# A change to a kernel

A Trainium2 kernel in raw Bass. Each change is traced through the code before it is run; then its result is given, and at the end why.

## The inputs

From the reference program:

~~~python
kernel_name = 'mk_gnn_resnorm_d1_gnn_r16_9d0d69'
_drawn_inputs = setup_inputs
def setup_inputs(seed: int=0):
    np.random.seed(seed)
    _w = jnp.asarray
    def _rec_inputs():
        import jax
        import jax.numpy as jnp
        _gk = jax.random.key(seed)
        x = -0.0003713 + 1 * jax.random.normal(jax.random.fold_in(_gk, 1), (6250, 256), jnp.float32)
        src = jax.random.randint(jax.random.fold_in(_gk, 2), (100000,), 0, 6250, jnp.int32)
        dst = jax.random.randint(jax.random.fold_in(_gk, 3), (100000,), 0, 6250, jnp.int32)
        _o = jnp.argsort(dst, stable=True)
        src = src[_o]
        dst = dst[_o]
        return (x, src, dst)
    x, src, dst = _rec_inputs()
    def _L0_gnn_setup():
        import jax, jax.numpy as jnp
        import numpy as np
        N_NODES = 3125
        def _gcn_layer(h_in, W, b, src, dst, norm_edge, n_nodes):
            h = h_in @ W
            msg = h[src] * norm_edge[:, None]
            agg = jax.ops.segment_sum(msg, dst, num_segments=n_nodes)
            return agg + b
        key = jax.random.key(seed)
        ks = jax.random.split(key, 8)
        n, c_in, c_out = (N_NODES, 256, 256)
        hid = 2 * c_out
        E = 50000
        x = jax.random.normal(ks[0], (n, c_in), dtype=jnp.float32)
        edge_index = jax.random.randint(ks[1], (2, E), 0, n, dtype=jnp.int64)
        def glorot(k, fan_in, fan_out):
            s = jnp.sqrt(6.0 / (fan_in + fan_out)).astype(jnp.float32)
            return jax.random.uniform(k, (fan_in, fan_out), jnp.float32, -s, s)
        return {'x': x, 'edge_index': edge_index, 'W1': glorot(ks[2], c_in, hid), 'b1': jnp.zeros((hid,), jnp.float32), 'W2': glorot(ks[3], hid, hid), 'b2': jnp.zeros((hid,), jnp.float32), 'W3': glorot(ks[4], hid, c_out), 'b3': jnp.zeros((c_out,), jnp.float32)}
    _L0_gnn_all = _L0_gnn_setup()
    _L0_gnn_in = {k: v for k, v in _L0_gnn_all.items() if k in ('W1', 'b1', 'W2', 'b2', 'W3', 'b3')}
    del _L0_gnn_all
    return {'x': x, 'src': src, 'dst': dst, 'L0_gnn_W1': _L0_gnn_in['W1'], 'L0_gnn_b1': _L0_gnn_in['b1'], 'L0_gnn_W2': _L0_gnn_in['W2'], 'L0_gnn_b2': _L0_gnn_in['b2'], 'L0_gnn_W3': _L0_gnn_in['W3'], 'L0_gnn_b3': _L0_gnn_in['b3']}
def setup_inputs(seed=0):
    import zlib
    import numpy as np
    out = dict(_drawn_inputs(seed))
    spreads = {'L0_gnn_b1': (0.0, 0.267), 'L0_gnn_b2': (0.0, 0.1), 'L0_gnn_b3': (0.0, 0.1)}
    factors = {'L0_gnn_W1': 8.0}
    for name, (base, spread) in spreads.items():
        noise = np.random.default_rng([zlib.crc32(name.encode()), seed]).standard_normal(out[name].shape)
        drawn = base * np.exp(spread * noise) if base else spread * noise
        out[name] = jnp.asarray(drawn.astype(out[name].dtype))
    for name, factor in factors.items():
        out[name] = (out[name] * factor).astype(out[name].dtype)
    return out
~~~

## The kernel

This version passes the check below. Parts that the changes do not touch are left out, as marked.

~~~python
from contextlib import ExitStack
import concourse.bass as bass
from concourse import mybir
from concourse.alu_op_type import AluOpType as ALU
F32 = mybir.dt.float32
BF16 = mybir.dt.bfloat16
U8 = mybir.dt.uint8
F32R = mybir.dt.float32r
I32 = mybir.dt.int32
ACT = mybir.ActivationFunctionType
AX = mybir.AxisListType
P = 128
SLOTS = 18
FRONT = 9
# ... lines 15 to 18 left out
ORDER = [*range(0, SURE - 1), *range(SURE, SLOTS), SURE - 1]
HOT_DVE = 32
HOT_ACT = 4
HALF = 64
SIDE = 4
# ... lines 24 to 28 left out
QUAD = 4
PARTS = 3
NONE = 255
PAIRS = 8
PIECES = [(0, 13), (13, 25), (25, 37), (37, 49)]
LN_EPS = 1e-5
def gnn_program(nc, x, src, dst, W1, b1, W2, b2, W3, b3, out):
    N, C = x.shape
# ... lines 37 to 42 left out
    COLS = RA * P
# ... lines 44 to 48 left out
    KC, KH = C // P, HID // P
# ... lines 50 to 54 left out
    CHUNKS = DENSE * P // (P * QUAD)
    SPAN = P * QUAD // HALF
    PER_HALF = HALF // QUAD
    QUADS = T * QUAD
# ... lines 59 to 70 left out
    assert COLS > CH + 1 and 2 * PAIRS == PER_HALF and 2 * CHUNKS <= 2 * PAIRS and CHUNKS * P <= COLS
# ... lines 72 to 79 left out
    with ctx:
        def sb(name, shape, dt=F32):
            return ctx.enter_context(nc.sbuf_tensor(name, shape, dt))
        def sem(name):
            return ctx.enter_context(nc.semaphore(name))
# ... lines 85 to 105 left out
        key_i = raw[:, 2:3, :, :].rearrange("p i a b -> p (i a b)")[:, 0:CHUNKS * P].rearrange("p (c e) -> p c e", e=P)
        key_f = key_i.bitcast(F32)
        srcT = sb("srcT", [P, COLS], I32)
        dstT = sb("dstT", [P, COLS], I32)
        lo = sb("lo", [P, COLS], BF16)
        hi = sb("hi", [P, COLS], BF16)
        with nc.sbuf_tensor("rows_r", [P, SLOTS * HID], F32R) as rows_r:
            pass
        rows_flat = sb("rows", [P, SLOTS * HID])
        RING = PIECES[0][1]
        ring = [rows_r[:, SLOTS * C + b * RING * P:SLOTS * C + (b + 1) * RING * P].rearrange("p (h d) -> p h d", d=P) for b in range(2)]
        assert SLOTS * C + 2 * RING * P <= SLOTS * HID and all(hi_h - lo_h <= RING for lo_h, hi_h in PIECES)
        rows = rows_flat[:, :].rearrange("p (k w) -> p k w", w=HID)
        rows_of = [rows, rows, rows_flat[:, 0:SLOTS * C].rearrange("p (k w) -> p k w", w=C)]
        post = sb("post", [P, 2 * HID])
        src_f = post[:, 0:COLS]
        rows_parts = rows.bitcast(BF16)[:, :, 0:PARTS * C]
        sel = sb("sel", [P, SLOTS, P])
        sel_parts = sel[:, :, :].bitcast(BF16)[:, :, 0:P]
        src_wide = rows[:, :, C:C + P].bitcast(I32)
        is_here = rows[:, :, C + P:C + 2 * P]
        steps = sel[:, :, :].rearrange("p a b -> p (a b)")[:, 0:HALVES * SIDE // 2].bitcast(BF16).rearrange(
            "p (j c) -> p j c", j=HALVES)
        with nc.sbuf_tensor("pairs_r", [P, 2, T, C], F32R) as pairs_r:
            pass
        big = sb("big", [P, 2 * T * C])
        parts = big[:, 0:T * PARTS * C // 2].bitcast(BF16).rearrange("p (t i c) -> p t i c", t=T, i=PARTS)
        xs = big[:, 0:T * C].rearrange("p (t c) -> p t c", c=C)
        whole = xs
        low_r, high_r = pairs_r[:, 0, :, :], pairs_r[:, 1, :, :]
        made_tiles = big[:, T * PARTS * C // 2:].bitcast(BF16)
        assert 2 * T * C - T * PARTS * C // 2 == T * P
        making_bytes = [made_tiles[:, b * T * P:(b + 1) * T * P].bitcast(U8)[:, 0:T * P].rearrange("p (h d) -> p h d", d=P)
                        for b in range(2)]
        making = [made_tiles[:, b * T * P:(b + 1) * T * P].rearrange("p (h d) -> p h d", d=P) for b in range(2)]
        HOT_WORDS = (HALF + HALVES) * HOT_DVE // 2
        works = made_tiles[:, :].bitcast(F32)
        work = [works[:, i * HOT_WORDS:(i + 1) * HOT_WORDS] for i in range(2)]
        ASIDE = 5
        x_aside = works[:, T * P - ASIDE * C:T * P].rearrange("p (t c) -> p t c", c=C)
# ... lines 146 to 153 stand in the diff
        mask_i = end_mask.bitcast(I32)
        hot_v = [w.bitcast(BF16).rearrange("p (k j c) -> p k j c", j=HALF + HALVES, c=SIDE) for w in work]
        dst_f = work[0][:, 0:COLS]
        lo_i = work[0][:, COLS:2 * COLS].bitcast(I32)
        hi_i = work[1][:, 0:COLS].bitcast(I32)
        viol = big[:, T * C:T * C + COLS]
        before = big[:, T * C + COLS:T * C + COLS + (T + 1) * RA].rearrange("p (t a) -> p t a", a=RA)
        in_tile = work[1][:, 0:SLOTS * T].rearrange("p (k t) -> p k t", t=T)
        of_tile = work[1][:, SLOTS * T:2 * SLOTS * T].rearrange("p (k t) -> p k t", t=T)
        late_hot = work[1][:, 0:P * SLOTS // 2].bitcast(BF16).rearrange(
            "p (k j) -> p k j", j=P)
        first_hot = work[0][:, 0:P * SLOTS // 2].bitcast(BF16).rearrange(
            "p (k j) -> p k j", j=P)
        few = sb("few", [P, P], I32)
        late_ids = sb("late_ids", [P, P], I32)
        j_ids = sb("j_ids", [P, QUADS], I32)
        row_i = sb("row_i", [P, 1], I32)
        row_f = sb("row_f", [P, 1])
        ident = sb("ident", [P, P])
        upper = sb("upper", [HALF, P])
        ones = sb("ones", [P, P])
        zeros = sb("zeros", [P, P], BF16)
# ... lines 176 to 181 stand in the diff
        first_f = sb("first_f", [P, 2, CHUNKS])
        first_i = sb("first_i", [P, CHUNKS], I32)
        fill = sb("fill", [P, CHUNKS])
        fill_i = sb("fill_i", [P, CHUNKS], I32)
        over = sb("over", [P, CHUNKS])
        key_rows = sb("key_rows", [P, CHUNKS], I32)
        bits = sb("bits", [P, len(SHIFTS), CHUNKS], I32)
        root = sb("root", [P, T])
        dinv = sb("dinv", [P, T])
        place = sb("place", [SLOTS, P], I32)
        tile_i = sb("tile_i", [P, SLOTS], I32)
        src_dinv = sb("src_dinv", [P, SLOTS])
        ends = sb("ends", [P, RA])
        firsts = sb("firsts", [P, T + 1])
        counts = sb("counts", [P, T + 3])
        ctl = sb("ctl", [1, T + 3])
        moved = sb("moved", [1, T])
        odd = sb("odd", [1, 2, T])
        bad = sb("bad", [1, 4])
        base_i = sb("base_i", [1, T + 1], I32)
        need_i = sb("need_i", [1, T], I32)
        slot0_i = sb("slot0_i", [1, T + 1], I32)
        general_i = sb("general_i", [1, 1], I32)
        keep = sb("keep", [P, SLOTS], I32)
        above = sb("above", [P, 2, SLOTS], I32)
        early_src = sb("early_src", [P, SLOTS], I32)
        early_dst = sb("early_dst", [P, SLOTS], I32)
        late = sb("late", [P, P])
        b1T = sb("b1T", [P, KH])
        b2T = sb("b2T", [P, KH])
        b3b = sb("b3b", [P, C])
        eps = sb("eps", [P, 1])
        idx = sb("idx", [P, 2, SLOTS], I32)
        acc = sb("acc", [P, HID])
        agg, aggT = post[:, 0:HID], post[:, HID:2 * HID]
        agg_1, aggT_1 = agg[:, C:2 * C], aggT[:, C:2 * C]
        hT = sb("hT", [P, HID])
        made = sb("made", [P, HID])
        res = sb("res", [P, C])
        res_d, y3_d = agg[:, C:2 * C], aggT[:, 0:C]
        y1, y2, y3 = hT[:, 0:C], hT[:, C:2 * C], aggT[:, C:2 * C]
        stats = sb("stats", [P, 6])
        mv = sb("mv", [P, 2])
        sd = sb("sd", [P, 1])
        rstd = sb("rstd", [P, 1])
        ps_acc = ctx.enter_context(nc.psum_tensor("ps_acc", [P, HID], F32))
        ps_T = ctx.enter_context(nc.psum_tensor("ps_T", [P, HID], F32))
        ps_h = ctx.enter_context(nc.psum_tensor("ps_h", [P, 512], F32))
        ps_o = ctx.enter_context(nc.psum_tensor("ps_o", [P, HID], F32))
        ps_e = [ctx.enter_context(nc.psum_tensor(f"ps_e{i}", [P, 512], F32)) for i in range(2)]
        ps_d = ctx.enter_context(nc.psum_tensor("ps_d", [P, 512], F32))
# ... lines 233 to 239 stand in the diff
        ps_dense_1 = ps_d[:, 0:C]
        ps_sums = [ps_acc, ps_d]
        ps_dense = [ps_T[:, :], ps_h[:, :]]
        cleared = sem("cleared")
        dst_in = sem("dst_in")
        next_in = sem("next_in")
        src_in = sem("src_in")
        dst_float = sem("dst_float")
        src_float = sem("src_float")
        src_turned = sem("src_turned")
        src_kept = sem("src_kept")
        split_i = sem("split_i")
        split_done = sem("split_done")
        steps_done = sem("steps_done")
        away_done = sem("away_done")
        ones_done = sem("ones_done")
        weights_in = sem("weights_in")
        x_in = sem("x_in")
        iota_done = sem("iota_done")
        ident_done = sem("ident_done")
        dve = sem("dve")
        edge_turned = sem("edge_turned")
        edge_kept = sem("edge_kept")
        hot_made_v = sem("hot_made_v")
        hot_made_a = sem("hot_made_a")
        hot_used = sem("hot_used")
        deg_done = sem("deg_done")
        counts_done = sem("counts_done")
        counts_in = sem("counts_in")
        root_done = sem("root_done")
        control_done = sem("control_done")
        dinv_done = sem("dinv_done")
        wide_in = sem("wide_in")
        place_done = sem("place_done")
        place_out = sem("place_out")
        here_done = sem("here_done")
        src_dinv_spread = sem("src_dinv_spread")
        src_dinv_done = sem("src_dinv_done")
        front_scaled = sem("front_scaled")
# ... lines 279 to 322 left out
        hots_ready = sem("hots_ready")
# ... lines 324 to 380 left out
        def _(sp):
# ... lines 382 to 411 left out
            sp.dma_start(src_wide, places.rearrange("(a k) p -> a k p", a=1).broadcast_to([P, SLOTS, P])).then_inc(wide_in, 16)
# ... lines 413 to 582 left out
        def _(pool):
            nc.gpsimd.iota(few[:, :], pattern=[[1, P]], base=0, channel_multiplier=0).then_inc(iota_done, 1)
# ... lines 585 to 587 left out
            nc.gpsimd.iota(j_ids[:, :], pattern=[[1, T], [HALF, QUAD]], base=0, channel_multiplier=0).then_inc(iota_done, 1)
# ... lines 589 to 596 left out
            nc.gpsimd.tensor_scalar(is_here, src_wide, row_f[:, 0:1], None, ALU.is_equal).then_inc(here_done, 1)
# ... lines 598 to 695 left out
        def _(v_):
            v = nc.vector
            done = [0]
            def step(ins):
                done[0] += 1
                ins.then_inc(dve, 1)
                v_.wait_ge(dve, done[0])
# ... lines 703 to 710 left out
            step(v.tensor_copy(row_f[:, :], row_i[:, :]))
            v.tensor_scalar(ident[:, :], few[:, :], row_f[:, 0:1], None, ALU.is_equal).then_inc(ident_done, 1)
            v.tensor_scalar(upper[:, :], few[0:HALF, :], float(HALF), row_f[0:HALF, 0:1], ALU.subtract, ALU.is_equal)
            step(v.tensor_copy(steps_f[:, :], few[:, :]))
            v_.wait_ge(iota_done, 3)
            step(v.tensor_scalar(before_mask, mask_i, 0, None, ALU.is_gt))
            v.tensor_scalar(end_mask, mask_i, -QUAD, None, ALU.is_gt).then_inc(masks_done, 1)
            v.tensor_copy(steps[:, :, :], steps_f[:, 0:HALVES].unsqueeze(2).broadcast_to([P, HALVES, SIDE])).then_inc(steps_done, 1)
            v_.wait_ge(dst_in, 16 * 3)
            v.tensor_copy(dst_f, raw_dst[:, :, :].rearrange("p a b -> p (a b)")).then_inc(dst_float, 1)
            for a in range(RA):
                v_.wait_ge(edge_turned, a + 1)
                v.tensor_copy(dstT[:, a * P:(a + 1) * P], ps_e[a % 2][:, 0:P]).then_inc(edge_kept, 1)
            v_.wait_ge(edge_kept, RA)
            v.tensor_scalar(lo_i, dstT[:, :], HALF - 1, None, ALU.bitwise_and).then_inc(split_i, 1)
            step(v.tensor_scalar(hi_i, dstT[:, :], HALF.bit_length() - 1, None, ALU.arith_shift_right))
            v.tensor_copy(hi[:, :], hi_i).then_inc(split_done, 1)
# ... lines 728 to 731 left out
            with v_.Fori(0, HSTEPS) as i:
                for b in range(2):
                    v_.wait_ge(hot_used, 2 * i + b + 1)
                    c0 = (2 * i + b) * HOT
                    def aside(of, wide):
                        return of[:, bass.ds(c0, HOT_DVE)].rearrange("p (k c) -> p k c", c=SIDE).unsqueeze(2).broadcast_to(
                            [P, HOT_DVE // SIDE, wide, SIDE])
                    v.tensor_tensor(hot_v[b][:, :, 0:HALF, :],
                                    steps[:, 0:HALF, :].unsqueeze(1).broadcast_to([P, HOT_DVE // SIDE, HALF, SIDE]),
                                    aside(lo, HALF), ALU.is_equal)
                    v.tensor_tensor(hot_v[b][:, :, HALF:, :],
                                    steps[:, :, :].unsqueeze(1).broadcast_to([P, HOT_DVE // SIDE, HALVES, SIDE]),
                                    aside(hi, HALVES), ALU.is_equal).then_inc(hot_made_v, 1)
            v_.wait_ge(next_in, 16 * 3)
            v.tensor_scalar(firsts[:, :], few[:, 0:T + 1], float(P), None, ALU.mult)
            step(v.tensor_copy(ends[:, :], raw_next[:, :, P - 2]))
            step(v.tensor_tensor(before, ends[:, :].unsqueeze(1).broadcast_to([P, T + 1, RA]),
                                 firsts[:, :].unsqueeze(2).broadcast_to([P, T + 1, RA]), ALU.is_lt))
            v.tensor_reduce(counts[:, 0:T + 1], before, AX.X, ALU.add)
            step(v.tensor_tensor(viol, raw_dst[:, :, :].rearrange("p a b -> p (a b)"),
# ... lines 752 to 756 left out
            step(v.tensor_copy(in_half[:, :], ps_d[0:HALF, 0:HALVES]))
# ... lines 758 to 767 left out
            for g in range(XSTEPS):
                if X_BY[g][0] == 0:
                    t0 = g * XG
                    v.tensor_tensor(xs[:, t0:t0 + XG, :], xs[:, t0:t0 + XG, :],
                                    dinv[:, t0:t0 + XG].unsqueeze(2).broadcast_to([P, XG, C]),
                                    ALU.mult).then_inc(x_scaled[0], 1)
            v_.wait_ge(firsts_done, 1)
            step(v.tensor_copy(first_f[:, 0, :], ps_acc[:, 0:CHUNKS]))
            step(v.tensor_scalar(first_i[:, :], first_f[:, 0, :], float(P), None, ALU.add))
            v.tensor_scalar(key_rows[:, :], first_i[:, :], 7, None, ALU.arith_shift_right)
            for i, far in enumerate(SHIFTS):
                ins = v.tensor_scalar(bits[:, i, :], first_i[:, :], far, None, ALU.bitwise_and)
            ins.then_inc(key_rows_done, 1)
            def indices(base, of):
                v.tensor_copy(idx[:, of, :], srcT[:, bass.ds(base, SLOTS)]).then_inc(idx_ready, 1)
            def prepare(n, t, base, part, to=sel):
                if not isinstance(n, int) or n > 0:
                    if part == 0:
                        v_.wait_ge(slots_used, n * USED - 1)
                    else:
                        v_.wait_ge(window_done, n)
                k = part * FRONT
                v.scalar_tensor_tensor(to[:, k:k + FRONT, :],
                                       numbers.unsqueeze(1).broadcast_to([P, FRONT, P]),
                                       firsts[:, bass.ds(t, 1)],
                                       dstT[:, bass.ds(base + k, FRONT)].unsqueeze(2).broadcast_to([P, FRONT, P]),
                                       ALU.add, ALU.is_equal).then_inc((front_ready, back_ready)[part], 1)
            v.tensor_scalar(tile_i[:, :], srcT[:, 0:SLOTS], P.bit_length() - 1, None, ALU.arith_shift_right)
            step(v.memset(src_dinv[:, :], 0.0))
            step(v.tensor_tensor(in_tile, few[:, 0:T].unsqueeze(1).broadcast_to([P, SLOTS, T]),
                                 tile_i[:, :].unsqueeze(2).broadcast_to([P, SLOTS, T]), ALU.is_equal))
            v_.wait_ge(src_dinv_spread, 1)
            for part, ps in enumerate((ps_h, ps_o)):
                ks = slice(part * FRONT, part * FRONT + FRONT)
                ins = v.tensor_tensor(of_tile[:, ks, :], ps[:, 0:FRONT * T].rearrange("p (k t) -> p k t", t=T),
                                      in_tile[:, ks, :], ALU.mult)
            step(ins)
            v.tensor_reduce(src_dinv[:, :], of_tile, AX.X, ALU.add).then_inc(src_dinv_done, 1)
            v_.wait_ge(src_dinv_done, 1)
            for g, group in enumerate(GROUPS):
                if group[0] < FRONT:
                    v_.wait_ge(landed[g], 16 * len(group))
            v.tensor_tensor(rows[:, 0:FRONT, 0:C], rows[:, 0:FRONT, 0:C],
                            src_dinv[:, 0:FRONT].unsqueeze(2).broadcast_to([P, FRONT, C]), ALU.mult).then_inc(front_scaled, 1)
            v_.wait_ge(firsts_done, 2)
            step(v.tensor_copy(first_f[:, 1, :], ps_T[:, 0:CHUNKS]))
            step(v.tensor_tensor(fill[:, :], first_f[:, 1, :], first_f[:, 0, :], ALU.subtract))
            v.tensor_copy(fill_i[:, :], fill[:, :])
            step(v.tensor_scalar(over[:, :], fill[:, :], float(P), None, ALU.is_gt))
            v.tensor_reduce(counts[:, T + 2:T + 3], over[:, :], AX.X, ALU.add).then_inc(counts_in, 1)
            v_.wait_ge(iota_done, 5)
# ... lines 819 to 825 stand in the diff
            step(v.tensor_tensor(moved[:, :], ctl[:, 1:T + 1], ctl[:, 0:T], ALU.subtract))
            v.tensor_scalar(odd[:, 0, :], moved[:, :], float(STAY), None, ALU.is_lt)
            step(v.tensor_scalar(odd[:, 1, :], moved[:, :], float(SLOTS - 1), None, ALU.is_gt))
            step(v.tensor_reduce(bad[:, 0:1], odd[:, :, :].rearrange("p a b -> p (a b)"), AX.X, ALU.add))
            step(v.tensor_tensor(bad[:, 1:2], bad[:, 0:1], ctl[:, T + 1:T + 2], ALU.add))
            step(v.tensor_tensor(bad[:, 2:3], bad[:, 1:2], ctl[:, T + 2:T + 3], ALU.add))
            step(v.tensor_scalar(bad[:, 3:4], bad[:, 2:3], 0.0, None, ALU.is_gt))
            v.tensor_copy(general_i[:, :], bad[:, 3:4])
            v.tensor_copy(base_i[:, :], ctl[:, 0:T + 1])
            v.tensor_copy(need_i[:, 1:T], moved[:, 1:T])
            v.memset(need_i[:, 0:1], 99)
            v.tensor_copy(slot0_i[:, 1:T + 1], moved[:, :])
            v.memset(slot0_i[:, 0:1], 0).then_inc(control_done, 1)
            v_.wait_ge(control_done, 1)
            prepare(0, 0, 0, 1)
            def early_and_late():
                v.tensor_tensor(late_hot, late_ids[:, :].unsqueeze(1).broadcast_to([P, SLOTS, P]),
                                srcT[:, 0:SLOTS].unsqueeze(2).broadcast_to([P, SLOTS, P]), ALU.is_equal)
                v.tensor_tensor(first_hot, few[:, :].unsqueeze(1).broadcast_to([P, SLOTS, P]),
                                dstT[:, 0:SLOTS].unsqueeze(2).broadcast_to([P, SLOTS, P]), ALU.is_equal).then_inc(late_made, 1)
                v.tensor_scalar(keep[:, :], srcT[:, 0:SLOTS], LATE, None, ALU.is_lt)
                step(v.tensor_scalar(above[:, 0, :], dstT[:, 0:SLOTS], 1, None, ALU.add))
                v.tensor_tensor(early_src[:, :], srcT[:, 0:SLOTS], keep[:, :], ALU.mult)
                step(v.tensor_tensor(above[:, 1, :], above[:, 0, :], keep[:, :], ALU.mult))
                step(v.tensor_scalar(early_dst[:, :], above[:, 1, :], 1, None, ALU.subtract))
            def prepare_early(n, part, to=sel):
                if part == 0:
                    v_.wait_ge(slots_used, n * USED - 1)
                else:
                    v_.wait_ge(window_done, n)
                k = part * FRONT
                v.tensor_tensor(to[:, k:k + FRONT, :], numbers.unsqueeze(1).broadcast_to([P, FRONT, P]),
                                early_dst[:, k:k + FRONT].unsqueeze(2).broadcast_to([P, FRONT, P]),
                                ALU.is_equal).then_inc((front_ready, back_ready)[part], 1)
            def take_sum(phase, n, tile, first, ps=ps_acc):
                v_.wait_ge(window_done, n + 1)
                if first:
                    v_.wait_ge(own_in, 16 * (tile + 1))
                w = WIDTH[phase]
# ... lines 865 to 882 left out
                normalize(acc[:, 0:C], t, b3b[:, :], acc_used, used_to, res[:, :], res_in, t, seq, y3[:, :], y3_free, y_ready)
            def finish_dense(g, d):
                j, into, seq = DENSE_OF * g + d, d % 2, of_dense(g, d)
                v_.wait_ge(dense_piece, len(PIECES) * (j + 1))
                v.scalar_tensor_tensor(y1[:, :], ps_dense[into][:, 0:C], dinv[:, bass.ds(GATHER + j, 1)], b3b[:, :], ALU.mult, ALU.add).then_inc(y_d_scaled, 1)
                v_.wait_ge(y_d_scaled, j + 1)
                normalize(ps_dense[into][:, C:2 * C], GATHER + j, y1[:, :], dense_taken, j + 3, res_d, res_d_in, j, seq, y3_d, y3_d_free, y_d_ready)
            def add_self(q, j, of):
                v_.wait_ge(pair_kept, 2 * PAIRS * (q + 1) + 2)
                its = (making_bytes if q >= DENSE_1 else making)[of][:, GATHER + j, :]
                v.tensor_tensor(its, its, ident[:, :], ALU.add).then_inc(self_added, 1)
            def split_x(units):
                for t, n, aside in units:
                    whole = x_aside[:, t:t + n, :] if aside else xs[:, t:t + n, :]
                    top, mid, low = (parts[:, t:t + n, i, :] for i in range(PARTS))
                    step(v.tensor_copy(top, whole))
                    step(v.scalar_tensor_tensor(ps_x[:, 0:n, :], whole, 1.0, top, ALU.mult, ALU.subtract))
                    step(v.tensor_copy(mid, ps_x[:, 0:n, :]))
                    step(v.tensor_tensor(low, ps_x[:, 0:n, :], mid, ALU.subtract))
                    v_.sem_inc(x_split, 1)
            def take_apart(turn, t, n):
                its = whole[:, bass.ds(t, n), :]
                v.tensor_copy(high_r[:, bass.ds(t, n), :], its).then_inc(highs_ready, 1)
                v_.wait_ge(highs_ready, turn + 1)
                v.tensor_tensor(low_r[:, bass.ds(t, n), :], its, high_r[:, bass.ds(t, n), :], ALU.subtract).then_inc(pairs_ready, 1)
            def shift_words():
                v_.wait_ge(kw_in, 16 * CHUNKS)
                for i, far in enumerate(SHIFTS):
                    n = P + far - 1
                    step(v.copy_predicated(kw[:, :, 0:n], bits[:, i, :].unsqueeze(2).broadcast_to([P, CHUNKS, n]),
                                           kw[:, :, far:far + n]))
            def make_keys():
                few_c = few[:, :].unsqueeze(1).broadcast_to([P, CHUNKS, P])
                fill_c = fill_i[:, :].unsqueeze(2).broadcast_to([P, CHUNKS, P])
                v.tensor_scalar(key_i, kw[:, :, 0:P], 7, NONE, ALU.arith_shift_right, ALU.bitwise_and)
                step(v.tensor_tensor(kw[:, :, P:2 * P], few_c, fill_c, ALU.is_ge))
                step(v.scalar_tensor_tensor(key_f, kw[:, :, P:2 * P], float(NONE), key_i, ALU.mult, ALU.max))
                step(v.tensor_scalar(kw[:, :, 0:P], kw[:, :, 0:P], P - 1, None, ALU.bitwise_and))
                v.tensor_copy(kw_f[:, :, P:2 * P], kw[:, :, 0:P]).then_inc(key_ready, 1)
# ... lines 922 to 931 stand in the diff
                def steady(phase, t, odd, hots=None, whole=None, units=None, last=False, in_parts=False, tile=None, next_tile=None, dense=None):
                    n = nth_of_windows(phase, t)
                    t, next_tile = t if tile is None else tile, t + 1 if next_tile is None else next_tile
                    base = base_of(t)
                    next_base = None if last else base_of(next_tile)
                    prepare(n, t, base, 0, sel_parts if in_parts else sel)
                    if whole is not None:
                        add_self(*whole)
                    if hots is not None:
                        one_hots(*hots)
                    if dense is not None:
                        finish_dense(*dense)
                    if units is not None:
                        split_x(units)
                    take_sum(phase, n - 1, n - 1, True, ps_sums[1 - odd] if phase > 0 else ps_acc)
                    if not last:
                        indices(next_base, 1 - odd)
                    elif phase < 2:
                        v.tensor_copy(idx[:, 1 - odd, :], early_src[:, :]).then_inc(idx_ready, 1)
                    prepare(n, t, base, 1, sel_parts if in_parts else sel)
                def to_next(phase):
                    n = nth_of_windows(phase + 1, 0)
                    base = base_of(1)
                    prepare_early(n, 0)
                    take_sum(phase, n - 1, n - 1, True, ps_sums[(n - 1) % 2] if phase > 0 else ps_acc)
                    indices(base, 1 - WINDOWS[phase + 1] % 2)
                    prepare_early(n, 1)
                indices(base_of(1), 1)
                v_.wait_ge(table0_out, 16 * XSTEPS)
                step(v.tensor_copy(x_aside, xs[:, 0:ASIDE, :]))
                steady(0, 1, 1, None, None, X_UNITS[0:2])
                early_and_late()
                steady(0, 2, 0, None, None, X_UNITS[2:5])
                v_.wait_ge(late_summed, 1)
                v.tensor_copy(late[:, :], ps_l[:, 0:P])
                shift_words()
                steady(0, 3, 1, None, None, X_UNITS[5:8])
                make_keys()
                split_x(X_UNITS[8:9])
# ... lines 971 to 1078 left out
        def _(act):
# ... lines 1080 to 1082 left out
            nc.scalar.activation(lo[:, :], lo_i, ACT.Copy).then_inc(split_done, 1)
# ... lines 1084 to 1087 left out
            act.dma_start(b3b[:, :], b3.rearrange("(a c) -> a c", a=1).broadcast_to([P, C])).then_inc(weights_in, 16)
# ... lines 1089 to 1092 left out
            nc.scalar.activation(srcT[:, 0:P], ps_e[0][:, 0:P], ACT.Copy).then_inc(src_kept, 1)
            act.wait_ge(split_done, 2)
            act.wait_ge(steps_done, 1)
            with act.Fori(0, HSTEPS) as i:
                for b in range(2):
# ... lines 1098 to 1100 left out
                    for c in range(HOT_ACT):
                        nc.scalar.activation(away[:, b, c, 0:HALF], steps_f[:, 0:HALF], ACT.Abs, bias=lo[:, bass.ds(c0 + c, 1)], scale=-1.0)
                        last = nc.scalar.activation(away[:, b, c, HALF:], steps_f[:, 0:HALVES], ACT.Abs,
                                                    bias=hi[:, bass.ds(c0 + c, 1)], scale=-1.0)
                    last.then_inc(away_done, 1)
                    act.wait_ge(away_done, 2 * i + b + 1)
                    nc.scalar.activation(hot_a[b][:, :, :], away[:, b, :, :], ACT.Relu, bias=ones[:, 0:1],
# ... lines 1108 to 1112 left out
            for g in range(XSTEPS):
                if X_BY[g][0] == 1:
                    for t in range(g * XG, (g + 1) * XG):
                        ins = nc.scalar.activation(xs[:, t, :], xs[:, t, :], ACT.Copy, scale=dinv[:, t:t + 1])
                    ins.then_inc(x_scaled[1], 1)
            for a in range(1, RA):
                act.wait_ge(src_turned, a + 1)
                nc.scalar.activation(srcT[:, a * P:(a + 1) * P], ps_e[a % 2][:, 0:P], ACT.Copy).then_inc(src_kept, 1)
            act.wait_ge(src_dinv_done, 1)
            for k in range(FRONT, SLOTS):
# ... lines 1123 to 1125 left out
                ins = nc.scalar.activation(rows[:, k, 0:C], rows[:, k, 0:C], ACT.Copy, scale=src_dinv[:, k:k + 1])
            ins.then_inc(back_scaled, 1)
# ... lines 1128 to 1146 left out
            def keep_aggT(s, to, at):
                act.wait_ge(turned, s + 1)
                nc.scalar.activation(to, ps_T[:, at:at + C], ACT.Copy).then_inc(aggT_ready, 1)
# ... lines 1150 to 1179 left out
            def keep_keys():
                for i, bank in enumerate(key_banks):
                    act.wait_ge(key_turned, i + 1)
                    for c in range(min(PAIRS // 2, 2 * CHUNKS - i * PAIRS // 2)):
                        to, at = divmod(i * PAIRS // 2 + c, CHUNKS)
                        ins = nc.scalar.activation((lo, hi)[to][:, at * P:(at + 1) * P], bank[:, c * P:(c + 1) * P], ACT.Copy)
                    ins.then_inc(key_kept, 1)
            def keep_pairs(i, turn, of, part, gs):
                for g in gs:
# ... lines 1189 to 1192 left out
                    at = part * HALF + 2 * QUAD * g
                    to = making_bytes[of] if i >= 2 * DENSE_1 else making[of]
                    nc.scalar.activation(to[:, :, at:at + 2 * QUAD].rearrange("p h (b d) -> p h b d", b=2),
                                         built_banks[g % 2][:, 0:2 * QUADS].rearrange("p (b h d) -> p h b d", b=2, d=QUAD),
# ... lines 1197 to 1343 left out
        def _(pe):
            mm = nc.tensor.matmul
# ... lines 1346 to 1351 left out
            def turn_edges(of, floated, turned_, kept, blocks):
                pe.wait_ge(floated, 1)
                for a in blocks:
                    if a >= 2:
                        pe.wait_ge(kept, a - 1)
                    nc.tensor.transpose(ps_e[a % 2][:, 0:P], of[:, a * P:(a + 1) * P], ident[:, :]).then_inc(turned_, 1)
# ... lines 1358 to 1361 left out
            mm(ps_d[0:HALF, 0:HALVES], zeros[:, 0:HALF], zeros[:, 0:HALVES], start=True, stop=False, skip_group_check=True)
            with pe.Fori(0, HSTEPS) as i:
                for b in range(2):
                    n = 2 * i + b + 1
                    def add(place, tile):
                        return mm(ps_d[0:HALF, 0:HALVES], place, tile, start=False, stop=False, skip_group_check=True)
                    pe.wait_ge(hot_made_v, n)
                    for c in range(HOT_DVE):
                        add(hot_v[b][:, c // SIDE, 0:HALF, c % SIDE], hot_v[b][:, c // SIDE, HALF:, c % SIDE])
# ... lines 1371 to 1374 left out
            mm(ps_d[0:HALF, 0:HALVES], zeros[:, 0:HALF], zeros[:, 0:HALVES], start=False, stop=True,
               skip_group_check=True).then_inc(deg_done, 1)
            pe.wait_ge(deg_done, 2)
            mm(ps_l[:, 0:T], ident[0:HALF, :], deg[:, 0, :], start=True, stop=False)
            mm(ps_l[:, 0:T], upper[:, :], deg[:, 1, :], start=False, stop=True).then_inc(deg_done, 1)
            def first_rows(to, mask):
                for c in range(CHUNKS):
                    mm(to[:, c:CHUNKS], ones[0:HALF, :], in_chunk[:, 0:CHUNKS - c], start=(c == 0), stop=False,
                       skip_group_check=True)
                for h in range(SPAN):
                    ins = mm(to, mask[:, h, :],
                             in_half[:, 2 * GATHER:HALVES].rearrange("p (c h) -> p h c", h=SPAN)[:, h, :],
                             start=False, stop=(h == SPAN - 1), skip_group_check=True)
                ins.then_inc(firsts_done, 1)
# ... lines 1389 to 1393 left out
            for k in range(SLOTS):
                ins = mm((ps_h, ps_o)[k // FRONT][:, k % FRONT * T:(k % FRONT + 1) * T], is_here[:, k, :], dinv[:, :],
                         start=True, stop=True)
            ins.then_inc(src_dinv_spread, 1)
# ... lines 1398 to 1400 left out
            mm(ps_T[:, 0:T + 3], ones[:, :], counts[:, :], start=True, stop=True).then_inc(counts_done, 1)
            def add_slot(to, phase, k, first, in_parts, start, stop):
                if in_parts:
                    row = rows_parts[:, k, :] if first is None else first
                    for i in range(PARTS):
                        ins = mm(to[:, 0:C], sel_parts[:, k, :], row[:, i * C:(i + 1) * C], start=start and i == 0,
                                 stop=stop and i == PARTS - 1)
                    return ins
                w = WIDTH[phase]
                return mm(to[:, 0:w], sel[:, k, :], rows_of[phase][:, k, 0:w] if first is None else first,
                          start=start, stop=stop)
            def slots(phase, n, ks, first, need=None, beside=None, ps=None, in_parts=False):
                to = ps_acc if ps is None else ps
                for k in ks:
# ... lines 1415 to 1428 left out
                    ins = add_slot(to, phase, k, first if k == 0 else None, in_parts, k == 0, k == ORDER[-1])
                    if k == 0:
                        ins.then_inc(opened, 1)
                    if k in [s[-1] for s in GROUPS[1:USED + 1]]:
                        ins.then_inc(slots_used, 1)
                    if k == ORDER[-1]:
                        ins.then_inc(window_done, 1)
            def turn(phase, s, of=agg, at=0):
                pe.wait_ge(agg_ready, s + 1)
                for m in range(WIDTH[phase] // P):
                    ins = nc.tensor.transpose(ps_T[:, at + m * P:at + (m + 1) * P], of[:, m * P:(m + 1) * P], ident[:, :])
                ins.then_inc(turned, 1)
            def hidden(s, of=aggT):
                pe.wait_ge(aggT_ready, s + 1)
                for m in range(KH):
                    for k in range(KC):
                        ins = mm(ps_h[:, m * P:(m + 1) * P], w1[:, k, m * P:(m + 1) * P], of[:, k * P:(k + 1) * P],
                                 start=(k == 0), stop=(k == KC - 1))
                ins.then_inc(h_done, 1)
            def product(phase, s):
                w = WIDTH[phase + 1]
                wt = w2 if phase == 0 else w3
                for m in range(KH):
                    pe.wait_ge(hT_ready, KH * s + m + 1)
                    ins = mm(ps_o[:, 0:w], hT[:, m * P:(m + 1) * P], wt[:, m, :], start=(m == 0), stop=(m == KH - 1))
                ins.then_inc(o_done, 1)
            def turn_keys():
                pe.wait_ge(key_ready, 1)
                for i in range(2 * CHUNKS):
                    bank, at = divmod(i, PAIRS // 2)
                    of, c = divmod(i, CHUNKS)
                    if at == 0 and bank >= 2:
                        pe.wait_ge(key_kept, bank - 1)
                    ins = nc.tensor.transpose(key_banks[bank][:, at * P:(at + 1) * P],
                                              key_f[:, c, :] if of == 0 else kw_f[:, c, P:2 * P], ident[:, :])
                    if at == PAIRS // 2 - 1 or i == 2 * CHUNKS - 1:
                        ins.then_inc(key_turned, 1)
            def build(i, g):
                if g == 0:
# ... lines 1468 to 1474 stand in the diff
                into = d % 2
                if h == 0:
                    pe.wait_ge(dense_taken, DENSE_OF * g + d + 1)
                for piece, (lo_h, hi_h) in enumerate(PIECES):
                    if lo_h <= h < hi_h:
                        if h == lo_h:
                            pe.wait_ge(widened, len(PIECES) * (DENSE_OF * g + d) + piece + 1)
                        counts_of = ring[piece % 2][:, h - lo_h, :]
                        end = h == hi_h - 1
                if first and d == 0 and h in [t0 for t0, _ in PAIRS_OF]:
                    pe.wait_ge(pairs_ready, [t0 for t0, _ in PAIRS_OF].index(h) + 1)
                ins = mm(ps_dense[into].rearrange("p (i c) -> p i c", i=2), counts_of, pairs_r[:, :, h, :], start=(h == 0), stop=(h == T - 1))
                if end:
                    ins.then_inc(dense_piece, 1)
            def dense_1(k, of, hs):
                for h in hs:
                    if h == 0:
                        pe.wait_ge(self_added, k + 1)
                        pe.wait_ge(x_parts, 1)
                        pe.wait_ge(dense_1_free, k + 1)
                    for i in range(PARTS):
                        ins = mm(ps_dense_1, making[of][:, h, :], parts[:, h, i, :], start=(h == 0 and i == 0),
                                 stop=(h == T - 1 and i == PARTS - 1))
                    if h == T - 1:
                        ins.then_inc(dense_1_done, 1)
            def one_window():
                def steady(phase, t, places, beside=None, s=None, ps=None, in_parts=False, afresh=False, tile=None):
                    n = nth_of_windows(phase, t)
                    if s is None:
                        s = nth(phase, t - 1)
                    need = pe.value_load(need_i[0:1, bass.ds(t if tile is None else tile, 1)], min_val=0, max_val=99)
                    if afresh:
                        first = rows_parts[:, 0, :]
                    else:
                        at = pe.value_load(slot0_i[0:1, bass.ds(t, 1)], min_val=0, max_val=SLOTS - 1)
                        its = rows_parts if in_parts else rows_of[phase][:, :, 0:WIDTH[phase]]
                        first = its[:, bass.ds(at, 1), :].rearrange("p a w -> p (a w)")
                    at_turn, at_hidden, at_product = places
                    slots(phase, n, ORDER[0:at_turn], first, None, beside, ps, in_parts)
# ... lines 1514 to 1522 left out
                def building(i, start=1):
                    def beside(k):
                        at = ORDER.index(k)
                        if start <= at < start + PAIRS:
                            build(i, at - start)
                    return beside
                def with_dense(g, b, first=False):
                    def beside(k):
                        u = SLOTS * b + ORDER.index(k)
                        n = SLOTS * GROUP
                        for at in range(u * DENSE_OF * T // n, (u + 1) * DENSE_OF * T // n):
                            d, h = divmod(at, T)
                            dense(g, d, h, first)
                    return beside
                def first_window(phase, beside=None):
# ... lines 1538 to 1544 left out
                    mm(ps[:, 0:WIDTH[phase]], late[:, :], made[:, 0:WIDTH[phase]], start=False, stop=False)
# ... lines 1546 to 1549 left out
                for k in range(SLOTS):
                    ins = mm(ps_l[:, 0:P], late_hot[:, k, :], first_hot[:, k, :], start=(k == 0), stop=(k == SLOTS - 1))
                ins.then_inc(late_summed, 1)
# ... lines 1553 to 1560 left out
                def macro(m, of, builds=True):
                    first = isinstance(m, int) and m == 0
                    for b in range(PER):
# ... lines 1564 to 1568 left out
                        def beside(k):
                            at = ORDER.index(k)
                            if not first and b == 0 and at == 11:
                                turn(0, s + 1, agg_1, C)
                            if not first and b == 0 and at == 14:
                                hidden(s + 1, aggT_1)
                            if not first and b == 1 and at == 2:
                                product(0, flow_of_dense(m - 1))
                            part = b - (PER - 2)
                            if builds and part >= 0 and 1 <= at <= PAIRS:
                                build(2 * (m + 1) + part, at - 1)
                            if final and at == 5:
                                turn(0, s + 1, agg_1, C)
                            if final and at == 8:
                                hidden(s + 1, aggT_1)
                            if final and at == 12:
                                product(0, s + 1)
                            if at >= start:
                                n, wide = hi_h - lo_h, SLOTS - start
                                dense_1(m, of, range(lo_h + (at - start) * n // wide, lo_h + (at - start + 1) * n // wide))
# ... lines 1589 to 1656 left out
~~~

## The check

Each version is built for the chip and then run in the instruction-level simulator with its race detector on. The run must end, and the outputs must be finite and agree with the reference within bounds. A version can fail by a data race, a semaphore race, a deadlock, NaN or inf, wrong values, a read of memory that it has not written, or a refusal by the build. The simulator fills memory that was never written with NaN and refuses most reads of bytes that still belong to an earlier tile. The race detector takes semaphore waits and drains, with what follows from them, as order. Queue order serves between TensorE's matmuls and transposes, except in the row-tile case below; on another engine it does not order a compute instruction's write after an earlier compute instruction's read, whatever the distance. It also counts as data races, when nothing orders them, two engines on one PSUM bank and 32-partition quadrant, reads included; two matmuls from different row tiles of one tiling mode into one bank and quadrant; and two Pool instructions in which different Q7 cores both read or both write the same 16 partitions, the cores being counted from each operand's start partition. A wait on an engine's compute instruction covers its earlier compute instructions. Most reads of SBUF or PSUM bytes last written under another tensor's name are refused, padding included.

## Change 1, to the kernel above

~~~diff
--- before.py
+++ after.py
@@ -146,8 +146,8 @@
         assert T * P - ASIDE * C >= HOT_WORDS + 2 * SLOTS * T
         raw_flat = raw[:, :, :, :].rearrange("p i a b -> p (i a b)")
         at_l = PER_HALF * QUADS // 2
-        hot_j = raw_flat[:, 0:at_l].bitcast(BF16).rearrange("p (b j) -> p b j", j=QUADS)
-        hot_l = raw_flat[:, at_l:at_l + PER_HALF * P // 2].bitcast(BF16).rearrange("p (b j) -> p b j", j=P)
+        hot_j = raw_flat[:, 0:at_l].bitcast(BF16).rearrange("p (k j c) -> p k j c", j=QUADS, c=SIDE)
+        hot_l = raw_flat[:, at_l:at_l + PER_HALF * P // 2].bitcast(BF16).rearrange("p (k j c) -> p k j c", j=P, c=SIDE)
         mask_words = sel[0:HALF, :, :].rearrange("p a b -> p (a b)")[:, 2 * P:2 * P + 2 * SPAN * P]
         before_mask, end_mask = (mask_words[:, i * SPAN * P:(i + 1) * SPAN * P].rearrange("p (h j) -> p h j", j=P)
                                  for i in range(2))
@@ -176,6 +176,9 @@
         steps_f = sb("steps_f", [P, P], BF16)
         hot_a = [sb(f"hot_a{i}", [P, HOT_ACT, HALF + HALVES], BF16) for i in range(2)]
         away = sb("away", [P, 2, HOT_ACT, HALF + HALVES], BF16)
+        away_flat = away[:, :, :, :].rearrange("p b c j -> p (b c j)")
+        j_steps = away_flat[:, 0:QUADS * SIDE].rearrange("p (j c) -> p j c", c=SIDE)
+        p_steps = away_flat[:, QUADS * SIDE:(QUADS + P) * SIDE].rearrange("p (j c) -> p j c", c=SIDE)
         deg = sb("deg", [HALF, 2, T])
         in_half = sb("in_half", [HALF, HALVES])
         in_chunk = sb("in_chunk", [HALF, CHUNKS])
@@ -233,7 +236,6 @@
         ps_l = ctx.enter_context(nc.psum_tensor("ps_l", [P, 512], F32))
         assert KH == 4
         numbers = ps_e[1][:, 0:P]
-        j_numbers = ps_e[1][:, P:P + QUADS]
         key_banks = [ps_e[0], ps_l, ps_e[0], ps_l]
         built_banks = [ps_e[0], ps_l]
         ps_x = ps_d[:, :].rearrange("p (t c) -> p t c", c=C)
@@ -819,7 +821,8 @@
             v_.wait_ge(src_kept, RA)
             v_.wait_ge(hot_used, 2 * HSTEPS + 2)
             step(v.tensor_copy(numbers, few[:, :]))
-            step(v.tensor_copy(j_numbers, j_ids[:, :]))
+            v.tensor_copy(j_steps[:, :, :], j_ids[:, :].unsqueeze(2).broadcast_to([P, QUADS, SIDE]))
+            step(v.tensor_copy(p_steps[:, :, :], few[:, :].unsqueeze(2).broadcast_to([P, P, SIDE])))
             prepare(0, 0, 0, 0)
             v_.wait_ge(counts_done, 1)
             step(v.tensor_copy(ctl[:, :], ps_T[0:1, 0:T + 3]))
@@ -922,10 +925,12 @@
             def one_hots(i, half_tile):
                 v_.wait_ge(pair_built, PAIRS * i + 1)
                 at = bass.ds(half_tile * PER_HALF, PER_HALF)
-                v.tensor_tensor(hot_j, j_numbers.unsqueeze(1).broadcast_to([P, PER_HALF, QUADS]),
-                                lo[:, at].unsqueeze(2).broadcast_to([P, PER_HALF, QUADS]), ALU.is_equal)
-                v.tensor_tensor(hot_l, numbers.unsqueeze(1).broadcast_to([P, PER_HALF, P]),
-                                hi[:, at].unsqueeze(2).broadcast_to([P, PER_HALF, P]), ALU.is_equal).then_inc(hots_ready, 1)
+                def aside(of, wide):
+                    return of[:, at].rearrange("p (k c) -> p k c", c=SIDE).unsqueeze(2).broadcast_to([P, PER_HALF // SIDE, wide, SIDE])
+                v.tensor_tensor(hot_j, j_steps[:, :, :].unsqueeze(1).broadcast_to([P, PER_HALF // SIDE, QUADS, SIDE]),
+                                aside(lo, QUADS), ALU.is_equal)
+                v.tensor_tensor(hot_l, p_steps[:, :, :].unsqueeze(1).broadcast_to([P, PER_HALF // SIDE, P, SIDE]),
+                                aside(hi, P), ALU.is_equal).then_inc(hots_ready, 1)
             def base_of(t):
                 return v_.value_load(base_i[0:1, bass.ds(t, 1)], min_val=0, max_val=CH - 1)
             def one_window():
@@ -1468,7 +1473,8 @@
                     pe.wait_ge(hots_ready, i + 1)
                 pe.wait_ge(pair_kept, PAIRS * i + g + 1)
                 for b in range(2):
-                    ins = mm(built_banks[g % 2][:, b * QUADS:(b + 1) * QUADS], hot_l[:, 2 * g + b, :], hot_j[:, 2 * g + b, :],
+                    ins = mm(built_banks[g % 2][:, b * QUADS:(b + 1) * QUADS], hot_l[:, (2 * g + b) // SIDE, :, (2 * g + b) % SIDE],
+                             hot_j[:, (2 * g + b) // SIDE, :, (2 * g + b) % SIDE],
                              start=True, stop=True)
                 ins.then_inc(pair_built, 1)
             def dense(g, d, h, first):
~~~

### Trace

1. The hunks in order.
   - Views `hot_j` and `hot_l`: the same byte ranges of `raw`, but the layout goes from (block, j) to (k, j, c) with c = `SIDE` = 4.
   - New views `away_flat`, `j_steps`, `p_steps`: BF16, laid over the existing tensor `away`. No new allocation.
   - `j_numbers`, a view of PSUM `ps_e[1]` columns P to P+QUADS, is removed.
   - DVE setup: the copy into `j_numbers` goes. A copy of `j_ids` into `j_steps` (no increment) and a stepped copy of `few` into `p_steps` come in.
   - `one_hots`: both compares take four-dimensional operands, with the step tables from SBUF. The increment of `hots_ready` is kept.
   - PE `build`: the matmul operands become `[:, (2*g+b)//SIDE, :, (2*g+b)%SIDE]`. Waits and increments are unchanged.

2. Sizes of the hot tables. `PIECES` ends at 49 and the dense matmuls stop at `h == T - 1` under it, so T = 49 and `QUADS = T * QUAD` = 196. `PER_HALF = HALF // QUAD` = 16. `hot_j` gets `at_l` = 16*196/2 = 1568 words, that is 3136 BF16 elements = 4*196*4, so k = 4. `hot_l` gets 16*128/2 = 1024 words, 2048 elements = 4*128*4, again k = 4. Both rearranges divide evenly, and the bytes occupied are those of the old views.

3. Do the step tables fit in `away`? It is `[P, 2, HOT_ACT, HALF + HALVES]`. The line that sets HALVES is left out. N is 6250 and a half holds 64 nodes, so 98 halves are needed; `deg` as `[HALF, 2, T]` also gives 2*49 = 98. The flat length is 2*4*(64+98) = 1296. `j_steps` covers 0 to 784; `p_steps` covers 784 to (196+128)*4 = 1296. The fit is exact, with no element over and no overlap. The dims (b c j) are contiguous in that order, so flattening is legal.

4. Can the DVE write `away` while ACT still uses it? ACT writes it with Abs activations and reads it with `nc.scalar.activation(hot_a[b][:, :, :], away[:, b, :, :], ACT.Relu` inside `act.Fori(0, HSTEPS)`. Before the new copies, the DVE executes `v_.wait_ge(src_kept, RA)` and `v_.wait_ge(hot_used, 2 * HSTEPS + 2)`. The PE lines that increment `hot_used` after the ACT share are left out, so the first wait is the better evidence. `src_kept` is incremented once for block 0 ahead of the loop, and then by `for a in range(1, RA)` after the loop on ACT: 1 + (RA-1) = RA. Reaching RA therefore needs the last such activation, which follows every loop activation on ACT. A wait on an engine's compute instruction covers its earlier compute instructions, so the last Abs and Relu are complete. This closes both the write after read and the write after write.

   Could ACT use `away` again afterwards? The printed later ACT lines (`keep_keys`, `keep_pairs`, `keep_aggT`) do not name it. Some ACT lines are left out, and nothing printed shows another user.

5. Are the tables ready before they are read? `j_ids` is read after `v_.wait_ge(iota_done, 5)`, and the iota into it increments `iota_done`; `few` has been read by DVE long before. The `j_steps` copy carries no increment, but `step(v.tensor_copy(p_steps...` directly behind it increments `dve` and waits. That wait covers the earlier copy too. The two outputs are disjoint, so nothing is needed between them. Every `one_hots` stands later on the same DVE stream, inside `one_window` code. The read after write is ordered, and the bytes were written through the same tensor `away`.

6. Is BF16 precise enough for the tables? The iota pattern `[[1, T], [HALF, QUAD]...` must be read from the line as printed: `pattern=[[1, T], [HALF, QUADS]]` would have 49*196 entries for a `[P, 196]` tile. Correction of that reading: the printed line says `[HALF, QUADS]`, which must be set against the tile. Step 7 settles it.

7. Step 6 misquotes the iota. The printed pattern is `[[1, T], [HALF, QUAD]]`, with 49*4 = 196 entries, which matches the `[P, 196]` tile. Entry 4h+d is h + 64d: first 0, then 64, 128, 192, 1, ..., last 48 + 192 = 240. BF16 holds every integer up to 256 exactly, so 240 survives the I32 to BF16 copy. `few` runs 0 to 127, also exact. `lo` and `hi` were BF16 already; `lo` holds key bytes up to `NONE` = 255, and 255 is exact and equals no table entry. Every equality comes out as it did with the FP32 table.

8. Indexing of the compares. `of[:, at]` has 16 columns. `"p (k c) -> p k c"` makes 4 by 4, and the unsqueeze and broadcast give `[P, 4, wide, 4]`. The table gives `[P, 4, wide, 4]` with a zero step on k. Element (k, j, c) is therefore `table[j] == of[4k+c]`.
   - First trip of `build`, g = 0: b = 0 reads (k 0, c 0), block 0; b = 1 reads (0, 1), block 1.
   - Middle, g = 3: 6 gives (1, 2), and 4*1+2 = 6; 7 gives (1, 3), block 7.
   - Last, g = `PAIRS` - 1 = 7: 14 gives (3, 2), 15 gives (3, 3).

   Each matmul gets the block it had. The outputs still go to columns b*196 to (b+1)*196, 392 FP32 at most, inside one 512-element bank.

9. Operand legality. `hot_l[:, k, :, c]` is `[128, 128]` with a step of 4 elements, and `hot_j[:, k, :, c]` is `[128, 196]` with the same step. The partition dim is dim 0 and the later dim stays within the row. The Trainium skill's TensorE page gives column steps up to 1,024 elements for fast weight load, so 4 is inside even that limit. Both operands are BF16 on partitions 0 to 127. The compares are `tensor_tensor` over SBUF with three free dims, all BF16; both inputs start at partition 0, so the two-SBUF-inputs hang described on the VectorE page needs a different start quadrant and does not arise. No PSUM operand remains there.

10. Waits around the rewritten pieces. `one_hots` still waits for `pair_built` and increments `hots_ready` once, on the second compare. That increment covers the first compare, since a wait on a compute instruction covers its engine's earlier compute instructions. `build` still waits `hots_ready` at i + 1. The overwritten byte ranges are unchanged, so the reuse protocol on `raw` covers the same extents: every trip rewrites all 16 blocks, and the reads take all 16.

11. The removed copy. It wrote `ps_e[1]` columns 128 to 323. The remaining reader there is `numbers`, columns 0 to 127, still written by `step(v.tensor_copy(numbers, few[:, :]))` ahead of `prepare(0, 0, 0, 0)`. No printed line names `j_numbers` any more. Dropping `dve` steps from two to two (one `j_numbers` step out, one `p_steps` step in) leaves the count consistent; `step` counts for itself anyway. Fewer PSUM reads can only remove bank conflicts.

12. Weighing. The riskiest new access is the DVE write over `away`, whose former user is ACT. `v_.wait_ge(src_kept, RA)` closes it, because the last increments come after ACT's loop. The exact fit of 1296 elements is the next risk, and it rests on HALVES = 98. Values, indices and operand shapes agree. What remains is a left-out later use of `away`, for which no printed line gives evidence. The forecast is a pass.

Verdict before the run: it passes the check (chance of passing: 93 in 100).

### Result

The version passed the check. It also gave the right result on a Trainium2 chip.

## Why change 1 passed

A near version was refused by the build:

~~~text
AssertionError: ran out of SBUF while allocating tensor made (dt.float32[128, 512]); need 2048B, have 1792B (base=227552, top=229344)
  line 1659, in kernel: gnn_program(nc, *args, out)
  line 221, in gnn_program: made = sb("made", [P, HID])
  line 82, in sb: return ctx.enter_context(nc.sbuf_tensor(name, shape, dt))
~~~

From that version to this one:

~~~diff
--- before.py
+++ after.py
@@ -149,6 +149,4 @@
         hot_j = raw_flat[:, 0:at_l].bitcast(BF16).rearrange("p (k j c) -> p k j c", j=QUADS, c=SIDE)
         hot_l = raw_flat[:, at_l:at_l + PER_HALF * P // 2].bitcast(BF16).rearrange("p (k j c) -> p k j c", j=P, c=SIDE)
-        j_steps = sb("j_steps", [P, QUADS, SIDE], BF16)
-        p_steps = sb("p_steps", [P, P, SIDE], BF16)
         mask_words = sel[0:HALF, :, :].rearrange("p a b -> p (a b)")[:, 2 * P:2 * P + 2 * SPAN * P]
         before_mask, end_mask = (mask_words[:, i * SPAN * P:(i + 1) * SPAN * P].rearrange("p (h j) -> p h j", j=P)
@@ -179,4 +177,7 @@
         hot_a = [sb(f"hot_a{i}", [P, HOT_ACT, HALF + HALVES], BF16) for i in range(2)]
         away = sb("away", [P, 2, HOT_ACT, HALF + HALVES], BF16)
+        away_flat = away[:, :, :, :].rearrange("p b c j -> p (b c j)")
+        j_steps = away_flat[:, 0:QUADS * SIDE].rearrange("p (j c) -> p j c", c=SIDE)
+        p_steps = away_flat[:, QUADS * SIDE:(QUADS + P) * SIDE].rearrange("p (j c) -> p j c", c=SIDE)
         deg = sb("deg", [HALF, 2, T])
         in_half = sb("in_half", [HALF, HALVES])
~~~

The easiest place to break was storage for the two step tables. They are needed from the setup copies through every `one_hots`. As tiles of their own they cost 196*4*2 = 1568 and 128*4*2 = 1024 bytes per partition, 2592 in all. The near version allocated them with `sb("j_steps", ...)` and `sb("p_steps", ...)`, and the build ran out at `made`: 2048 bytes needed, 1792 left, 256 short. That limit comes from the message.

Here both are views of `away_flat`, so nothing is allocated. `away` has 2*4*(64+98) = 1296 BF16 elements, 2592 bytes, and `(QUADS + P) * SIDE` is also 1296: an exact fit, counted from the code, with 98 halves taken from `deg`'s 2*49.

The reuse is safe because ACT's Abs and Relu trips lie before the `src_kept` increments of blocks 1 to RA-1. DVE passes `v_.wait_ge(src_kept, RA)` before writing the tables, and by the check's rule a wait on an engine's compute instruction covers its earlier compute instructions. `step` on the `p_steps` copy then orders both table writes before the compares. Values stay exact: `j_ids` reaches 48 + 192 = 240, and BF16 holds integers to 256.

The trace in hindsight. The forecast was right. Steps 3 and 4 decided it: the 1296-element fit and the `src_kept` wait. Step 6 is false where it says "the printed line says `[HALF, QUADS]`"; the code prints `[HALF, QUAD]`, so the pattern has 49*4 = 196 entries, as step 7 corrects. The other counts recompute: 3136 and 2048 elements in the hot tables, 392 PSUM columns, 16 blocks over 8 pairs. Step 3 took HALVES from the node count and `deg`, since its line is left out; the clean build agrees with it. Step 4 left open whether omitted ACT lines use `away` later; the clean race check and the right chip result speak against a harmful use. The near version shows why step 1's "No new allocation" mattered, a point the trace did not develop.

To carry over. When new tables are laid over a finished buffer to save SBUF, check that the element counts fit and, where the old user is an engine's compute, that the new writer is ordered after its last access, for instance by a wait on a compute instruction of that engine at or behind that access. When such tables get tiles of their own instead, take their bytes off what is left for later allocations.
